# Rotary embedding of q and k redistributed: ACT evacuates PSUM, DVE multiplies by cosine, Pool multiplies by sine and adds

A Trainium2 kernel in raw Bass, reviewed for correctness before it was run.

## The reference

~~~python
import numpy as np
import jax
import jax.numpy as jnp
def _softmax(x, axis=-1):
    return jax.nn.softmax(x, axis=axis)
def _gelu(x):
    return jax.nn.gelu(x, approximate=True)
def _silu(x):
    return jax.nn.silu(x)
def _sigmoid(x):
    return jax.nn.sigmoid(x)
def _layernorm(x, axis=-1, eps=1e-05):
    m = jnp.mean(x, axis=axis, keepdims=True)
    v = jnp.var(x, axis=axis, keepdims=True)
    return (x - m) / jnp.sqrt(v + eps)
def _scatter_add(tgt, idx, src, axis=0):
    return tgt.at[idx].add(src)
def _segment_sum(src, seg, n):
    return jax.ops.segment_sum(src, seg, n)
kernel_name = 'mk_adaln_d1_jaxref_r8_02c83b'
def setup_inputs(seed: int=0):
    np.random.seed(seed)
    _w = jnp.asarray
    def _L0_attn_setup():
        import jax, jax.numpy as jnp
        import numpy as np
        H, KV, HD, HID = (32, 8, 128, 512)
        THETA, FACTOR, HI_FF, LO_FF, ORIG_MAX = (500000.0, 8.0, 4.0, 1.0, 1024)
        def _llama3_inv_freq():
            inv = 1.0 / THETA ** (np.arange(0, HD, 2, dtype=np.float64) / HD)
            wavelen = 2.0 * np.pi / inv
            low_wl = ORIG_MAX / LO_FF
            high_wl = ORIG_MAX / HI_FF
            smooth = (ORIG_MAX / wavelen - LO_FF) / (HI_FF - LO_FF)
            scaled = np.where(wavelen > low_wl, inv / FACTOR, inv)
            mid = (wavelen <= low_wl) & (wavelen >= high_wl)
            scaled = np.where(mid, (1 - smooth) * inv / FACTOR + smooth * inv, scaled)
            return scaled.astype(np.float32)
        def _rope_cos_sin(T):
            inv = _llama3_inv_freq()
            pos = np.arange(T, dtype=np.float32)
            freqs = pos[:, None] * inv[None, :]
            emb = np.concatenate([freqs, freqs], axis=-1)
            return (jnp.asarray(np.cos(emb)), jnp.asarray(np.sin(emb)))
        def _rotate_half(x):
            x1, x2 = jnp.split(x, 2, axis=-1)
            return jnp.concatenate([-x2, x1], axis=-1)
        key = jax.random.key(seed)
        ks = jax.random.split(key, 5)
        s = 1.0 / np.sqrt(HID)
        return {'x': jax.random.normal(ks[0], (1, 256, HID), jnp.float32), 'wq': jax.random.normal(ks[1], (HID, H * HD), jnp.float32) * s, 'wk': jax.random.normal(ks[2], (HID, KV * HD), jnp.float32) * s, 'wv': jax.random.normal(ks[3], (HID, KV * HD), jnp.float32) * s, 'wo': jax.random.normal(ks[4], (H * HD, HID), jnp.float32) * s}
    _L0_attn_in = _L0_attn_setup()
    def _L0_ffn_setup():
        import jax, jax.numpy as jnp
        import numpy as np
        M = 512
        K = 512
        def _make_2to4_mask(key, shape):
            scores = jax.random.normal(key, shape)
            g = scores.reshape(shape[0], shape[1] // 4, 4)
            rank = jnp.argsort(jnp.argsort(-jnp.abs(g), axis=-1), axis=-1)
            return (rank < 2).reshape(shape).astype(jnp.float32)
        key = jax.random.key(seed)
        k_x, k_w12, k_b12, k_w3, k_b3, k_m = jax.random.split(key, 6)
        x = jax.random.normal(k_x, (4, 256, K), dtype=jnp.float32)
        w12_dense = jax.random.normal(k_w12, (2 * M, K), dtype=jnp.float32) * (1.0 / np.sqrt(K))
        mask12 = _make_2to4_mask(k_m, (2 * M, K))
        w12 = w12_dense * mask12
        b12 = jax.random.normal(k_b12, (2 * M,), dtype=jnp.float32) * 0.01
        w3 = jax.random.normal(k_w3, (M, M), dtype=jnp.float32) * (1.0 / np.sqrt(M))
        b3 = jax.random.normal(k_b3, (M,), dtype=jnp.float32) * 0.01
        return {'x': x, 'w12': w12, 'b12': b12, 'w3': w3, 'b3': b3}
    _L0_ffn_in = _L0_ffn_setup()
    _L0_c = _w((lambda *s: np.random.randn(*s).astype(np.float32) * 0.05)(2, 512))
    _L0_wmod = _w((lambda *s: np.random.randn(*s).astype(np.float32) * 0.05)(512, 6 * 512) * 512 ** (-0.5))
    _d = {'L0_attn_x': _L0_attn_in['x'], 'L0_attn_wq': _L0_attn_in['wq'], 'L0_attn_wk': _L0_attn_in['wk'], 'L0_attn_wv': _L0_attn_in['wv'], 'L0_attn_wo': _L0_attn_in['wo'], 'L0_ffn_w12': _L0_ffn_in['w12'], 'L0_ffn_b12': _L0_ffn_in['b12'], 'L0_ffn_w3': _L0_ffn_in['w3'], 'L0_ffn_b3': _L0_ffn_in['b3'], 'L0_c': _L0_c, 'L0_wmod': _L0_wmod}
    _x0 = _d['L0_attn_x']
    _d['L0_attn_x'] = jax.random.normal(jax.random.fold_in(jax.random.key(seed), 1), (2, 512, 512), dtype=_x0.dtype)
    del _x0
    return _d
def reference(L0_attn_x, L0_attn_wq, L0_attn_wk, L0_attn_wv, L0_attn_wo, L0_ffn_w12, L0_ffn_b12, L0_ffn_w3, L0_ffn_b3, L0_c, L0_wmod):
    def _L0_attn_ref(x, wq, wk, wv, wo):
        import jax, jax.numpy as jnp
        import numpy as np
        H, KV, HD, HID = (32, 8, 128, 512)
        THETA, FACTOR, HI_FF, LO_FF, ORIG_MAX = (500000.0, 8.0, 4.0, 1.0, 1024)
        def _llama3_inv_freq():
            inv = 1.0 / THETA ** (np.arange(0, HD, 2, dtype=np.float64) / HD)
            wavelen = 2.0 * np.pi / inv
            low_wl = ORIG_MAX / LO_FF
            high_wl = ORIG_MAX / HI_FF
            smooth = (ORIG_MAX / wavelen - LO_FF) / (HI_FF - LO_FF)
            scaled = np.where(wavelen > low_wl, inv / FACTOR, inv)
            mid = (wavelen <= low_wl) & (wavelen >= high_wl)
            scaled = np.where(mid, (1 - smooth) * inv / FACTOR + smooth * inv, scaled)
            return scaled.astype(np.float32)
        def _rope_cos_sin(T):
            inv = _llama3_inv_freq()
            pos = np.arange(T, dtype=np.float32)
            freqs = pos[:, None] * inv[None, :]
            emb = np.concatenate([freqs, freqs], axis=-1)
            return (jnp.asarray(np.cos(emb)), jnp.asarray(np.sin(emb)))
        def _rotate_half(x):
            x1, x2 = jnp.split(x, 2, axis=-1)
            return jnp.concatenate([-x2, x1], axis=-1)
        B, T, _ = x.shape
        q = (x @ wq).reshape(B, T, H, HD).transpose(0, 2, 1, 3)
        k = (x @ wk).reshape(B, T, KV, HD).transpose(0, 2, 1, 3)
        v = (x @ wv).reshape(B, T, KV, HD).transpose(0, 2, 1, 3)
        cos, sin = _rope_cos_sin(T)
        q = q * cos + _rotate_half(q) * sin
        k = k * cos + _rotate_half(k) * sin
        rep = H // KV
        k = jnp.repeat(k, rep, axis=1)
        v = jnp.repeat(v, rep, axis=1)
        scores = jnp.einsum('bhtd,bhsd->bhts', q, k) * (1.0 / np.sqrt(HD))
        mask = jnp.tril(jnp.ones((T, T), dtype=bool))
        scores = jnp.where(mask, scores, -jnp.inf)
        att = jax.nn.softmax(scores, axis=-1)
        out = jnp.einsum('bhts,bhsd->bhtd', att, v)
        out = out.transpose(0, 2, 1, 3).reshape(B, T, H * HD)
        return out @ wo
    def _L0_ffn_ref(x, w12, b12, w3, b3):
        import jax, jax.numpy as jnp
        import numpy as np
        M = 512
        K = 512
        def _make_2to4_mask(key, shape):
            scores = jax.random.normal(key, shape)
            g = scores.reshape(shape[0], shape[1] // 4, 4)
            rank = jnp.argsort(jnp.argsort(-jnp.abs(g), axis=-1), axis=-1)
            return (rank < 2).reshape(shape).astype(jnp.float32)
        x12 = jnp.einsum('bsk,mk->bsm', x, w12) + b12
        x1, x2 = jnp.split(x12, 2, axis=-1)
        x4 = jax.nn.silu(x1) * x2
        return jnp.einsum('bsm,nm->bsn', x4, w3) + b3
    x = L0_attn_x
    mod = (_silu(L0_c) @ L0_wmod).reshape(L0_c.shape[0], 6, 1, -1)
    sa, ca, ga, sb, cb, gb = (mod[:, 0], mod[:, 1], mod[:, 2], mod[:, 3], mod[:, 4], mod[:, 5])
    ga = (2 * (ga >= 0) - 1) * jnp.maximum(jnp.abs(ga), 0.25)
    gb = (2 * (gb >= 0) - 1) * jnp.maximum(jnp.abs(gb), 0.25)
    h = _layernorm(x, axis=-1) * (1 + ca) + sa
    x = x + ga * _L0_attn_ref(h, L0_attn_wq, L0_attn_wk, L0_attn_wv, L0_attn_wo)
    h = _layernorm(x, axis=-1) * (1 + cb) + sb
    x = x + gb * _L0_ffn_ref(h, L0_ffn_w12, L0_ffn_b12, L0_ffn_w3, L0_ffn_b3)
    return x
_drawn_inputs = setup_inputs
def setup_inputs(seed=0):
    import zlib
    import numpy as np
    out = dict(_drawn_inputs(seed))
    spreads = {}
    factors = {'L0_ffn_b12': 31.663, 'L0_ffn_b3': 23.355}
    for name, (base, spread) in spreads.items():
        noise = np.random.default_rng([zlib.crc32(name.encode()), seed]).standard_normal(out[name].shape)
        drawn = base * np.exp(spread * noise) if base else spread * noise
        out[name] = jnp.asarray(drawn.astype(out[name].dtype))
    for name, factor in factors.items():
        out[name] = (out[name] * factor).astype(out[name].dtype)
    return out
~~~

## The kernel before

This version passed the check below.

Parts that the change does not touch are left out, as marked.

~~~python
import concourse.bass as bass
from concourse import mybir
from contextlib import ExitStack
import numpy as np
B, T, HID = 2, 512, 512
H, KV, HD = 32, 8, 128
FF = 512
P = 128
TT = T // P
KC = HID // P
REP = H // KV
STEPS = B * REP
EPS = 1e-5
SCALE = 1.0 / float(np.sqrt(HD))
MASKED = -1.0e30
LOWEST = -3.0e38
ROW_W = [P * (i + 1) for i in range(TT)]
ROW_AT = [sum(ROW_W[:i]) for i in range(TT)]
ROWS = sum(ROW_W)
COL_W = [T - P * j for j in range(TT)]
COL_AT = {0: 0, 1: COL_W[0], 3: COL_W[0] + COL_W[1], 2: COL_W[0] + COL_W[1] + COL_W[3]}
T_BANKS = [(0, T), (T, 2 * T), (2 * T, ROWS)]
def adaln_block(nc, x, wq, wk, wv, wo, w12, b12, w3, b3, c, wmod, cos_t, sin_t, mask_t, ident_t, out):
    f32, f32r, i32 = mybir.dt.float32, mybir.dt.float32r, mybir.dt.int32
    ALU, ACT = mybir.AluOpType, mybir.ActivationFunctionType
# ... lines 26 to 35 left out
    with st:
        def sb(name, shape, dt=f32):
            return st.enter_context(nc.sbuf_tensor(name, shape, dt))
        def sem(name):
            return st.enter_context(nc.semaphore(name))
# ... lines 41 to 53 left out
        with nc.sbuf_tensor("wmod_a", [P, KC, 2 * HID], f32) as wmod_a:
# ... lines 55 to 85 left out
        def bank(name):
            return st.enter_context(nc.psum_tensor(name, [P, 512], f32))
# ... lines 88 to 93 left out
        t_banks = [t_col0[:, :], t_col13[:, :], s_row1[:, T - COL_W[2]:T]]
        ln_banks = [[s_row1, s_row20, s_row3, t_col0], [t_col13, q_bank, o_bank, s_row1]]
        tables_in, x_in, c_in, wmod_in, wmod_b_in, b_in = (
            sem("tables_in"), [sem(f"x_in{b}") for b in range(B)], sem("c_in"), sem("wmod_in"),
            sem("wmod_b_in"), sem("b_in"))
        wq_in, wk_in, wv_in, wo_in = sem("wq_in"), sem("wk_in"), sem("wv_in"), sem("wo_in")
        wq_hi, wq_lo, wk_hi, wk_lo = sem("wq_hi"), sem("wq_lo"), sem("wk_hi"), sem("wk_lo")
        wv_hi, wv_lo, wo_hi, wo_lo = sem("wv_hi"), sem("wv_lo"), sem("wo_hi"), sem("wo_lo")
        dve_chain = sem("dve_chain")
        c_exped, c_ready, mod_made, mod_read, mod_ready = (
            sem("c_exped"), sem("c_ready"), sem("mod_made"), sem("mod_read"), sem("mod_ready"))
        moments_ready = sem("moments_ready")
        x_normed, x_turned, h_ready, h_hi, h_lo = (
            sem("x_normed"), sem("x_turned"), sem("h_ready"), sem("h_hi"), sem("h_lo"))
        k_proj, k_rot, k_sum, k_hi, k_lo = sem("k_proj"), sem("k_rot"), sem("k_sum"), sem("k_hi"), sem("k_lo")
        v_proj, v_copied, v_turned, v_hi, v_lo = (
            sem("v_proj"), sem("v_copied"), sem("v_turned"), sem("v_hi"), sem("v_lo"))
        q_proj, q_rot, q_sum, q_hi, q_lo = sem("q_proj"), sem("q_rot"), sem("q_sum"), sem("q_hi"), sem("q_lo")
        scores_ready, rows_maxed, negmax_ready, exp_done = (
            sem("scores_ready"), sem("rows_maxed"), sem("negmax_ready"), sem("exp_done"))
        inv_ready, probs_normed = sem("inv_ready"), sem("probs_normed")
        pT_turned, pT_hi, pT_lo = sem("pT_turned"), sem("pT_hi"), sem("pT_lo")
        attn_done, attn_hi, attn_lo = sem("attn_done"), sem("attn_hi"), sem("attn_lo")
        wo_made, wo_added = sem("wo_made"), sem("wo_added")
        w12_in, w3_in, f_turned, f_hi, f_lo = sem("w12_in"), sem("w3_in"), sem("f_turned"), sem("f_hi"), sem("f_lo")
        gate_wide, gate_turned, gate_copied = sem("gate_wide"), sem("gate_turned"), sem("gate_copied")
        xr_in = [sem(f"xr_in{i}") for i in range(2)]
        x_used, x1_normed, h2_turned, h2_ready, h2_hi, h2_lo = (
            sem("x_used"), sem("x1_normed"), sem("h2_turned"), sem("h2_ready"), sem("h2_hi"), sem("h2_lo"))
        b3_in, up_made, e_made, u_made, x4_made, x4_hi, x4_lo = (
            sem("b3_in"), sem("up_made"), sem("e_made"), sem("u_made"), sem("x4_made"), sem("x4_hi"), sem("x4_lo"))
# ... lines 125 to 129 left out
        v_flat = [v[:, :, :, :].rearrange("p b i d -> p b (i d)") for v in v_s]
        def x4_at(part, b, mc):
            if b == 1:
                return wo_s[part][:, mc, :]
# ... lines 134 to 140 left out
        PARTS = [(0, 0), (0, 1), (1, 0)]
# ... lines 142 to 162 left out
        def _(sp):
            for b in range(B):
                sp.dma_start(acc[:, TT * b:TT * (b + 1), :], x_tiles[:, TT * b:TT * (b + 1), :]).then_inc(x_in[b], 16)
                if b == 0:
                    sp.dma_start(wmod_a[:, :, :], wmod_v[:, :, 0:2 * HID]).then_inc(wmod_in, 16)
            sp.dma_start(wk_raw[:, :, :], wk_v[:, :, 0:HD]).then_inc(wk_in, 16)
            sp.dma_start(wq_raw[:, :, :], wq_v[:, :, 0:REP * HD]).then_inc(wq_in, 16)
            sp.dma_start(wv_raw[:, :, :], wv_v[:, :, 0:HD]).then_inc(wv_in, 16)
            sp.wait_ge(x_turned, B * KC)
            sp.dma_start(wmod_b, wmod_v[:, :, 2 * HID:4 * HID]).then_inc(wmod_b_in, 16)
# ... lines 173 to 175 left out
            def next_weights(g):
                need(sp, wk_lo, 1, g, 1)
                sp.dma_start(wk_raw[:, :, :], wk_v[:, :, bass.ds((g + 1) * HD, HD)]).then_inc(wk_in, 16)
                need(sp, wq_lo, REP, g, REP)
                sp.dma_start(wq_raw[:, :, :], wq_v[:, :, bass.ds((g + 1) * (REP * HD), REP * HD)]).then_inc(wq_in, 16)
                need(sp, wv_lo, 1, g, 1)
                sp.dma_start(wv_raw[:, :, :], wv_v[:, :, bass.ds((g + 1) * HD, HD)]).then_inc(wv_in, 16)
                need(sp, wo_lo, REP, g, REP)
                sp.dma_start(wo_raw[:, :, :], wo_v[:, bass.ds((g + 1) * REP, REP), :]).then_inc(wo_in, 16)
# ... lines 185 to 207 left out
        def _(pe):
# ... lines 209 to 213 left out
            def modulation(slab, first, count, dst):
# ... lines 215 to 218 left out
                last.then_inc(mod_made, 1)
            def project_k(g, b, m_off):
                need(pe, wk_lo, 1, g, m_off // 2 + 1)
                product(x_bank[:, :], lambda a, k: wk_s[a][:, k, :],
                        lambda a, k: hT[a][:, k, b * T:(b + 1) * T], range(KC)).then_inc(k_proj, 1)
            def project_v(g, b, m_off):
                need(pe, wv_lo, 1, g, m_off // 2 + 1)
                product(x_bank[:, :], lambda a, k: wv_s[a][:, k, :],
                        lambda a, k: hT[a][:, k, b * T:(b + 1) * T], range(KC)).then_inc(v_proj, 1)
            def turn_v(g, m_off):
                need(pe, v_copied, 2, g, m_off + 1)
                for i in range(TT):
                    last = pe.transpose(x_bank[:, i * P:(i + 1) * P], vT[:, i * P:(i + 1) * P], ident[:, :])
                last.then_inc(v_turned, 1)
            def project_q(g, j):
                ahead, b, h = head(j)
                need(pe, q_rot, STEPS, g, j)
                need(pe, wq_lo, REP, g, REP * ahead + h + 1)
                product(q_bank[:, :], lambda a, k: wq_s[a][:, h, k, :],
                        lambda a, k: hT[a][:, k, b * T:(b + 1) * T], range(KC)).then_inc(q_proj, 1)
            def scores(g, j):
                _, b, h = head(j)
                need(pe, q_lo, STEPS, g, j + 1)
                if h == 0:
                    need(pe, k_lo, 2, g, b + 1)
                need(pe, rows_maxed, 3 * STEPS, g, 3 * j)
                need(pe, pT_lo, 3 * STEPS, g, 3 * (j - 1))
# ... lines 246 to 283 left out
            def group(g, first=False, last=False):
                for j in range(STEPS):
                    scores(g, j)
                    if not (first and j == 0):
                        turn_probs(g, j - 1)
                    if not (last and j + 2 >= STEPS):
                        project_q(g, j + 2)
                    if j == 0:
                        if first:
                            need(pe, v_lo, 2, g, 1)
                        else:
                            need(pe, v_lo, 2, g, 1)
                        project_k(g, 1, 1)
                    if j in (1, 2) and not first:
                        if j == 1:
                            need(pe, k_rot, 2, g, 2)
                        free_x_after_wo(g, STEPS * 0 - TT + 2 * (j - 1))
                        project_out(g, 1, 2 * (j - 1), x_bank[:, :], g_off=-1)
                    if first and j == 2:
                        need(pe, k_rot, 2, g, 2)
                        pe.wait_ge(wmod_b_in, 16)
                        modulation(wmod_b, 2 * KC, 2 * KC, x_bank)
                        pe.wait_ge(wmod_in, 32)
                        modulation(wmod_a, 4 * KC, 2 * KC, x_bank)
                    if j == 3:
                        if first:
                            pe.wait_ge(mod_read, 2)
                        else:
                            free_x_after_wo(g, 0)
                        project_v(g, 1, 1)
                    if j == 4 and not last:
                        need(pe, v_lo, 2, g, 2)
                        project_k(g, 0, 2)
                    if j in (5, 6):
                        if j == 5 and not last:
                            need(pe, k_rot, 2, g, 3)
                        if j == 5 and last:
                            need(pe, v_lo, 2, g, 2)
                        free_x_after_wo(g, 2 * (j - 5))
                        project_out(g, 0, 2 * (j - 5), x_bank[:, :])
                    if j == 7 and not last:
                        free_x_after_wo(g, TT)
                        project_v(g, 0, 2)
                    if not (first and j == 0):
                        attend(g, j - 1)
                    if j in (1, 2) and not first:
                        free_x_after_wo(g, -TT + 2 * (j - 1) + 1)
                        project_out(g, 1, 2 * (j - 1) + 1, x_bank[:, :], g_off=-1)
                    if j == 3:
                        turn_v(g, 1)
                    if j in (5, 6):
                        free_x_after_wo(g, 2 * (j - 5) + 1)
                        project_out(g, 0, 2 * (j - 5) + 1, x_bank[:, :])
                    if j == 7 and not last:
                        turn_v(g, 2)
                    if j == 7 and last:
                        free_x_after_wo(g, TT)
                        need(pe, q_rot, STEPS, g, STEPS)
            pe.wait_ge(tables_in, 64)
            pe.wait_ge(c_ready, 1)
            pe.wait_ge(wmod_in, 16)
            modulation(wmod_a, 0, KC, x_bank)
            modulation(wmod_a[:, :, HID:2 * HID], KC, KC, x_bank)
            for b in range(B):
                pe.wait_ge(x_normed, TT * (b + 1))
                for k in range(KC):
                    if b == 1 and k == KC - 1:
                        pe.wait_ge(h_ready, 1)
                    for i in range(TT):
                        last = pe.transpose(ln_banks[b][k][:, i * P:(i + 1) * P],
                                            acc[:, TT * b + i, k * P:(k + 1) * P], ident[:, :])
                    last.then_inc(x_turned, 1)
            pe.wait_ge(mod_read, 1)
            pe.wait_ge(h_lo, KC)
            project_k(0, 0, 0)
            pe.wait_ge(h_ready, B * KC)
            project_q(0, 0)
            pe.wait_ge(k_rot, 1)
            project_v(0, 0, 0)
            project_q(0, 1)
            turn_v(0, 0)
            pe.wait_ge(h_lo, B * KC)
            group(0, first=True)
            with pe.Fori(1, KV - 1) as g:
                group(g)
            group(KV - 1, last=True)
            turn_probs(KV - 1, STEPS - 1, final=True)
            def turn_f(u, src):
                if u >= 2:
                    pe.wait_ge(f_lo, u - 1)
# ... lines 374 to 419 left out
                    product(h2_banks[i][:, :], lambda a, m: x4_at(a, b, m)[:, i * P:(i + 1) * P],
                            lambda a, m: w3T[a][:, m, :], range(FF // P)).then_inc(down_made, 1)
        @block.vector
        def _(dve):
            chain = [0]
            def link(ins):
                chain[0] += 1
                ins.then_inc(dve_chain, 1)
                dve.wait_ge(dve_chain, chain[0])
            half = HD // 2
            def rotate(src, cos_part, sin_part):
                nc.vector.tensor_tensor(cos_part, src[:, :], cos_sb[:, :], ALU.mult)
                nc.vector.tensor_tensor(sin_part[0:half, :], src[half:HD, :], sin_sb[half:HD, :], ALU.mult)
                return nc.vector.tensor_tensor(sin_part[half:HD, :], src[0:half, :], sin_sb[0:half, :], ALU.mult)
            def rotate_k(g, m_off):
                need(dve, k_lo, 2, g, m_off)
                need(dve, k_proj, 2, g, m_off + 1)
                rotate(x_bank, k_tmp[:, 0, :], k_tmp[:, 1, :]).then_inc(k_rot, 1)
            def rotate_q(g, j):
                need(dve, q_lo, STEPS, g, j - 1)
                need(dve, q_proj, STEPS, g, j + 1)
                rotate(q_bank, q_tmp[:, j % 2, 0, :], q_tmp[:, j % 2, 1, :]).then_inc(q_rot, 1)
            def maxima(g, j):
                s = j % 2
                need(dve, pT_turned, 3 * STEPS, g, 3 * (j - 1))
                for k, tiles in enumerate(((1,), (2, 0), (3,))):
                    need(dve, scores_ready, 3 * STEPS, g, 3 * j + k + 1)
                    nc.vector.memset(wait_mark[:, s, k:k + 1], 0.0)
                    for i in tiles:
                        last = nc.vector.tensor_tensor_reduce(
                            probs[:, s, ROW_AT[i]:ROW_AT[i] + ROW_W[i]], s_out[i], mask_sb[:, T - ROW_W[i]:T],
                            1.0, LOWEST, ALU.add, ALU.max, row_max[:, s, i:i + 1])
                    last.then_inc(rows_maxed, 1)
                need(dve, rows_maxed, 3 * STEPS, g, 3 * j + 3)
                nc.vector.tensor_scalar(neg_max[:, s, :], row_max[:, s, :], -SCALE, None, ALU.mult).then_inc(negmax_ready, 1)
            def normalise(g, j):
                s = j % 2
                need(dve, exp_done, STEPS, g, j + 1)
# ... lines 458 to 468 left out
            def attn_low(g, j):
                need(dve, attn_hi, STEPS, g, j + 1)
                s = j % STEPS
                nc.vector.tensor_tensor(attn[1][:, s, :], o_bank[:, :], attn[0][:, s, :].bitcast(f32),
                                        ALU.subtract).then_inc(attn_lo, 1)
            def v_low(g, b, m_off):
                need(dve, v_hi, 2, g, m_off + 1)
                nc.vector.tensor_tensor(v_flat[1][:, b, :], x_bank[:, :], v_flat[0][:, b, :].bitcast(f32),
                                        ALU.subtract).then_inc(v_lo, 1)
            def add_out(g, w, w_off, first=False, src=None):
                src = x_bank if src is None else src
                need(dve, wo_made, STEPS, g, w_off + 1)
                if first:
                    nc.vector.tensor_copy(acc[:, w, :], src[:, :]).then_inc(wo_added, 1)
                else:
                    nc.vector.tensor_tensor(acc[:, w, :], src[:, :], acc[:, w, :], ALU.add).then_inc(wo_added, 1)
            def group(g, first=False, last=False):
                for j in range(STEPS):
                    maxima(g, j)
                    if not (first and j == 0):
                        probs_low(g, j - 1)
                    if not (last and j + 2 >= STEPS):
                        rotate_q(g, j + 2)
                    normalise(g, j)
                    if j == 0:
                        rotate_k(g, 1)
                    if j == 4 and not last:
                        rotate_k(g, 2)
                    if j in (1, 2) and not first:
                        add_out(g, TT + 2 * (j - 1), -TT + 2 * (j - 1))
                    if j in (5, 6):
                        add_out(g, 2 * (j - 5), 2 * (j - 5), first=first)
                    if first and j == 2:
                        dve.wait_ge(mod_made, 4)
                        nc.vector.tensor_copy(mod[:, 2 * KC:6 * KC, :].rearrange("p m b -> p (m b)"),
                                              x_bank[:, 4 * KC:12 * KC]).then_inc(mod_read, 1)
                        dve.wait_ge(mod_read, 2)
                        nc.vector.memset(acc[:, TT:2 * TT, :], 0.0)
                        nc.vector.tensor_scalar(one_plus[:, KC:2 * KC, :], mod[:, 4 * KC:5 * KC, :], 1.0, None, ALU.add)
                        for a, m in enumerate((2, 5)):
                            src = mod[:, m * KC:(m + 1) * KC, :]
                            sign = gate_sign[:, a * KC:(a + 1) * KC, :]
                            size = gate[:, a * KC:(a + 1) * KC, :]
                            link(nc.vector.tensor_scalar(sign, src, 0.0, 2.0, ALU.is_ge, ALU.mult))
                            link(nc.vector.tensor_scalar(sign, sign, -1.0, None, ALU.add))
                            link(nc.vector.tensor_tensor(size, src, sign, ALU.mult))
                            link(nc.vector.tensor_scalar(size, size, 0.25, None, ALU.max))
# ... lines 516 to 524 left out
                    if j == 7 and not last:
                        v_low(g, 0, 2)
            def layer_norm_stats(w, src):
                link(nc.vector.bn_stats(stats[:, w, :], src))
                nc.vector.bn_aggr(moments[:, w, :], stats[:, w, :]).then_inc(moments_ready, 1)
# ... lines 530 to 542 left out
            link(nc.vector.reciprocal(c_silu[:, :, :], c_exp[:, :, :]))
            nc.vector.tensor_tensor(c_silu[:, :, :], c_silu[:, :, :], cT[:, :, :], ALU.mult).then_inc(c_ready, 1)
            def norm_x(b):
                dve.wait_ge(x_in[b], 16)
# ... lines 547 to 549 left out
                for w in range(TT * b, TT * (b + 1)):
                    nc.vector.tensor_scalar(acc[:, w, :], acc[:, w, :], moments[:, w, 0:1], rstd[:, w, :],
                                            ALU.subtract, ALU.mult).then_inc(x_normed, 1)
            def modulate_x(b):
                for k in range(KC):
                    u = KC * b + k
                    dve.wait_ge(x_turned, u + 1)
                    if u >= 2:
                        dve.wait_ge(h_lo, u - 1)
                    nc.vector.tensor_scalar(k_tmp[:, u % 2, :], ln_banks[b][k][:, :], one_plus[:, k, b:b + 1],
                                            mod[:, k, b:b + 1], ALU.mult, ALU.add).then_inc(h_ready, 1)
            norm_x(0)
            norm_x(1)
            dve.wait_ge(mod_made, 2)
            nc.vector.tensor_copy(mod[:, 0:2 * KC, :].rearrange("p m b -> p (m b)"),
                                  x_bank[:, 0:4 * KC]).then_inc(mod_read, 1)
            dve.wait_ge(mod_read, 1)
            link(nc.vector.tensor_scalar(one_plus[:, 0:KC, :], mod[:, KC:2 * KC, :], 1.0, None, ALU.add))
            modulate_x(0)
            modulate_x(1)
            dve.wait_ge(h_lo, B * KC)
            rotate_k(0, 0)
            rotate_q(0, 0)
            rotate_q(0, 1)
            v_low(0, 0, 0)
            group(0, first=True)
            with dve.Fori(1, KV - 1) as g:
                group(g)
            group(KV - 1, last=True)
            probs_low(KV - 1, STEPS - 1)
            def f_low(u):
                dve.wait_ge(f_hi, u + 1)
                dst, bnk = f_place(u), (q_bank, x_bank)[u % 2]
                nc.vector.tensor_tensor(dst[1], bnk[:, :], dst[0].bitcast(f32), ALU.subtract).then_inc(f_lo, 1)
            for u in range(KC):
# ... lines 585 to 602 left out
            def second_norm(b):
                for w in range(TT * b, TT * (b + 1)):
                    link(nc.vector.tensor_tensor(acc[:, w, :], acc[:, w, :], gate_w[0][b], ALU.mult))
                    dve.wait_ge(xr_in[w % 2], 16 * (w // 2 + 1))
                    nc.vector.tensor_tensor(acc[:, w, :], acc[:, w, :], x_ring[w % 2], ALU.add).then_inc(x_used, 1)
                    dve.wait_ge(x_used, w + 1)
                    layer_norm_stats(w, acc[:, w, :])
                norm_scale(b, TT * (B + b + 1))
                for w in range(TT * b, TT * (b + 1)):
                    if b == 1:
                        dve.wait_ge(h2_turned, KC)
                    nc.vector.tensor_scalar(xn2[:, w % TT, :], acc[:, w, :], moments[:, w, 0:1], rstd[:, w, :],
                                            ALU.subtract, ALU.mult).then_inc(x1_normed, 1)
            def modulate_x1(b):
                for k in range(KC):
# ... lines 618 to 621 left out
                    nc.vector.tensor_scalar(h2_tmp[:, u % 2, :], h2_banks[k][:, :], one_plus[:, KC + k, b:b + 1],
                                            mod[:, 3 * KC + k, b:b + 1], ALU.mult, ALU.add).then_inc(h2_ready, 1)
            def gate_up(b):
                for m in range(FF // P):
# ... lines 626 to 634 left out
                    nc.vector.scalar_tensor_tensor(out=r, in0=x2b[:, :], scalar=b12T[:, KC + m:KC + m + 1], in1=e,
                                                   op0=ALU.add, op1=ALU.mult).then_inc(x4_made, 1)
            def finish(b):
                for i in range(TT):
# ... lines 639 to 642 left out
                    link(nc.vector.tensor_tensor(tmp, tmp, gate_w[1][b], ALU.mult))
                    nc.vector.tensor_tensor(acc[:, w, :], acc[:, w, :], tmp, ALU.add).then_inc(y_made, 1)
            second_norm(0)
            modulate_x1(0)
# ... lines 647 to 653 left out
        def _(act):
            def split_hi(dst, src, done):
                nc.scalar.activation(dst, src, ACT.Copy).then_inc(done, 1)
            def wq_high(g, h, g_off):
                need(act, wq_in, 16, g, 16 * (g_off + 1))
# ... lines 659 to 678 left out
                    split_hi(pT[0][:, lo:hi], t_banks[k], pT_hi)
            def exponents(g, j):
                s = j % 2
                need(act, negmax_ready, STEPS, g, j + 1)
                for i in range(TT):
                    span = probs[:, s, ROW_AT[i]:ROW_AT[i] + ROW_W[i]]
                    last = nc.scalar.activation(span, span, ACT.Exp, bias=neg_max[:, s, i:i + 1], scale=SCALE,
                                                accum_out=row_sum[:, s, i:i + 1])
                last.then_inc(exp_done, 1)
            def q_high(g, j):
                need(act, scores_ready, 3 * STEPS, g, 3 * (j - 1))
                need(act, q_sum, STEPS, g, j + 1)
                split_hi(qT[0][:, j % 2, :], q_tmp[:, j % 2, 0, :], q_hi)
            def k_high(g, b, m_off):
                need(act, scores_ready, 3 * STEPS, g, 3 * REP * (m_off - 1))
                need(act, k_sum, 2, g, m_off + 1)
                split_hi(kT[0][:, b, :], k_tmp[:, 0, :], k_hi)
            def v_copy(g, m_off):
                need(act, v_turned, 2, g, m_off)
                need(act, v_proj, 2, g, m_off + 1)
                split_hi(vT[:, :], x_bank[:, :], v_copied)
            def v_high(g, b, m_off):
                need(act, attn_done, STEPS, g, REP * (m_off - 1))
                need(act, v_turned, 2, g, m_off + 1)
                split_hi(v_flat[0][:, b, :], x_bank[:, :], v_hi)
            def attn_high(g, j):
                need(act, attn_done, STEPS, g, j + 1)
                if j >= 0:
                    need(act, wo_made, STEPS, g, TT * (j // REP - 1))
                split_hi(attn[0][:, j % STEPS, :], o_bank[:, :], attn_hi)
            def group(g, first=False, last=False):
                for j in range(STEPS):
                    if not (first and j == 0):
                        probs_high(g, j - 1)
                    exponents(g, j)
                    if not (last and j + 2 >= STEPS):
                        q_high(g, j + 2)
                    if j == 3:
                        v_copy(g, 1)
                    if j == 7 and not last:
                        v_copy(g, 2)
                    if not (first and j == 0):
                        attn_high(g, j - 1)
                    if j == 0:
                        k_high(g, 1, 1)
                    if j == 4 and not last:
                        k_high(g, 0, 2)
                    if j == 3:
                        v_high(g, 1, 1)
                    if j == 7 and not last:
                        v_high(g, 0, 2)
                    if j == 1 and not last:
                        wk_high(g, 1)
                    if j == 5 and not last:
                        wv_high(g, 1)
                    if 3 <= j <= 6 and not last:
                        wq_high(g, j - 3, 1)
                    if j in (3, 4):
# ... lines 737 to 740 left out
            for dst, src in ((ident, ident_t), (cos_sb, cos_t), (sin_sb, sin_t), (mask_sb, mask_t)):
                act.dma_start(dst[:, :], src).then_inc(tables_in, 16)
            act.dma_start(b12T[:, :], b12.rearrange("(m p) -> p m", p=P), allow_slow_non_contiguous=True).then_inc(b_in, 16)
            act.wait_ge(c_in, 32)
            nc.scalar.activation(c_exp[:, :, :], cT[:, :, :], ACT.Exp, scale=-1.0).then_inc(c_exped, 1)
            act.wait_ge(b_in, 16)
            nc.scalar.activation(neg_b1[:, :], b12T[:, 0:KC], ACT.Copy, scale=-1.0)
            wk_high(0, 0)
            for u in range(B * KC):
                if u == KC:
                    wq_high(0, 0, 0)
                b, k = u // KC, u % KC
                act.wait_ge(h_ready, u + 1)
                split_hi(hT[0][:, k, b * T:(b + 1) * T], k_tmp[:, u % 2, :], h_hi)
            wv_high(0, 0)
            for h in range(1, REP):
                wq_high(0, h, 0)
            k_high(0, 0, 0)
            q_high(0, 0)
            v_copy(0, 0)
            q_high(0, 1)
            v_high(0, 0, 0)
            group(0, first=True)
            with act.Fori(1, KV - 1) as g:
                group(g)
            group(KV - 1, last=True)
            probs_high(KV - 1, STEPS - 1)
            def f_high(u):
                act.wait_ge(f_turned, u + 1)
                split_hi(f_place(u)[0], (q_bank, x_bank)[u % 2][:, :], f_hi)
            for u in range(KC):
                f_high(u)
# ... lines 773 to 798 left out
        def _(pool):
            def split_lo(dst, src, hi, done):
                nc.gpsimd.tensor_tensor(dst, src, hi.bitcast(f32), ALU.subtract).then_inc(done, 1)
            def wq_low(g, h, g_off):
                need(pool, wq_hi, REP, g, REP * g_off + h + 1)
                split_lo(wq_s[1][:, h, :, :], wq_raw[:, :, h * HD:(h + 1) * HD], wq_s[0][:, h, :, :], wq_lo)
            def wk_low(g, g_off):
                need(pool, wk_hi, 1, g, g_off + 1)
                split_lo(wk_s[1][:, :, :], wk_raw[:, :, :], wk_s[0][:, :, :], wk_lo)
            def wv_low(g, g_off):
                need(pool, wv_hi, 1, g, g_off + 1)
                split_lo(wv_s[1][:, :, :], wv_raw[:, :, :], wv_s[0][:, :, :], wv_lo)
            def wo_low(g, r):
                need(pool, wo_hi, REP, g, r + 1)
                split_lo(wo_s[1][:, r, :], wo_raw[:, r, :], wo_s[0][:, r, :], wo_lo)
            def q_add(g, j):
                need(pool, q_rot, STEPS, g, j + 1)
                s = j % 2
                nc.gpsimd.tensor_tensor(q_tmp[:, s, 0, :], q_tmp[:, s, 0, :], q_tmp[:, s, 1, :], ALU.add).then_inc(q_sum, 1)
            def q_low(g, j):
                need(pool, q_hi, STEPS, g, j + 1)
                split_lo(qT[1][:, j % 2, :], q_tmp[:, j % 2, 0, :], qT[0][:, j % 2, :], q_lo)
            def k_add(g, m_off):
                need(pool, k_rot, 2, g, m_off + 1)
                nc.gpsimd.tensor_tensor(k_tmp[:, 0, :], k_tmp[:, 0, :], k_tmp[:, 1, :], ALU.add).then_inc(k_sum, 1)
            def k_low(g, b, m_off):
                need(pool, k_hi, 2, g, m_off + 1)
                split_lo(kT[1][:, b, :], k_tmp[:, 0, :], kT[0][:, b, :], k_lo)
            def group(g, first=False, last=False):
                for j in range(STEPS):
                    if not (last and j + 2 >= STEPS):
                        q_add(g, j + 2)
                        q_low(g, j + 2)
                    if j == 0:
                        k_add(g, 1)
                        k_low(g, 1, 1)
                    if j == 4 and not last:
                        k_add(g, 2)
                        k_low(g, 0, 2)
                    if j == 1 and not last:
                        wk_low(g, 1)
                    if j == 5 and not last:
                        wv_low(g, 1)
                    if 3 <= j <= 6 and not last:
                        wq_low(g, j - 3, 1)
                    if j in (3, 4):
                        for r in range(2 * (j - 3), 2 * (j - 3) + 2):
                            wo_low(g, r)
            wk_low(0, 0)
            for u in range(B * KC):
                if u == KC:
                    wq_low(0, 0, 0)
                b, k = u // KC, u % KC
                pool.wait_ge(h_hi, u + 1)
                at = slice(b * T, (b + 1) * T)
                split_lo(hT[1][:, k, at], k_tmp[:, u % 2, :], hT[0][:, k, at], h_lo)
            wv_low(0, 0)
            for h in range(1, REP):
                wq_low(0, h, 0)
            k_add(0, 0)
            k_low(0, 0, 0)
            q_add(0, 0)
            q_low(0, 0)
            q_add(0, 1)
            q_low(0, 1)
            group(0, first=True)
            with pool.Fori(1, KV - 1) as g:
                group(g)
            group(KV - 1, last=True)
            for b in range(B):
                for k in range(KC):
                    u = KC * b + k
                    pool.wait_ge(h2_hi, u + 1)
                    split_lo(h2T[1][:, REP * b + k, :], h2_tmp[:, u % 2, :], h2T[0][:, REP * b + k, :], h2_lo)
                for m in range(FF // P):
                    u = TT * b + m
                    pool.wait_ge(x4_hi, u + 1)
                    split_lo(x4_at(1, b, m), up_tmp[u % 2][1], x4_at(0, b, m), x4_lo)
def rope_tables():
    theta, factor, hi_ff, lo_ff, orig_max = 500000.0, 8.0, 4.0, 1.0, 1024
    inv = 1.0 / theta ** (np.arange(0, HD, 2, dtype=np.float64) / HD)
    wavelen = 2.0 * np.pi / inv
    smooth = (orig_max / wavelen - lo_ff) / (hi_ff - lo_ff)
    scaled = np.where(wavelen > orig_max / lo_ff, inv / factor, inv)
    mid = (wavelen <= orig_max / lo_ff) & (wavelen >= orig_max / hi_ff)
    scaled = np.where(mid, (1 - smooth) * inv / factor + smooth * inv, scaled).astype(np.float32)
    freqs = np.arange(T, dtype=np.float32)[:, None] * scaled[None, :]
    cos, sin = np.cos(freqs).T, np.sin(freqs).T
    return (np.ascontiguousarray(np.concatenate([cos, cos])).astype(np.float32),
            np.ascontiguousarray(np.concatenate([sin, -sin])).astype(np.float32))
def causal_mask():
    mask = np.zeros((P, T), np.float32)
    mask[:, T - P:][np.triu_indices(P, 1)] = MASKED
    return mask
_INS = ['L0_attn_x', 'L0_attn_wq', 'L0_attn_wk', 'L0_attn_wv', 'L0_attn_wo', 'L0_ffn_w12', 'L0_ffn_b12',
        'L0_ffn_w3', 'L0_ffn_b3', 'L0_c', 'L0_wmod']
def kernel(**inputs):
    import concourse.bacc as _bacc
    from concourse.bass_utils import run_bass_kernel_spmd as _run
    nc = _bacc.Bacc("TRN2", target_bir_lowering=False, num_devices=1)
    cos, sin = rope_tables()
    given = [(n, np.ascontiguousarray(inputs[n])) for n in _INS]
    given += [("rope_cos", cos), ("rope_sin", sin), ("causal_mask", causal_mask()),
              ("identity", np.eye(P, dtype=np.float32))]
    arrays, args = {}, []
    for name, a in given:
        arrays[f"in_{name}_dram"] = a
        args.append(nc.dram_tensor(f"in_{name}_dram", a.shape, mybir.dt.from_np(a.dtype), kind="ExternalInput").ap())
    args.append(nc.dram_tensor("out_dram", (B, T, HID), mybir.dt.float32, kind="ExternalOutput").ap())
# ... lines 908 to 911 left out
~~~

## The change

The change takes the rotary step's PSUM reads off the vector engine. ACT copies each projected q or k tile out of its bank twice, once straight and once with the two 64-partition halves exchanged, and then frees the bank for the tensor engine. DVE multiplies the straight copy by the cosine table in place, while Pool multiplies the exchanged copy by a re-signed sine table and adds the two. The k split moves one step later and the q split to the end of its step, so that no engine waits directly on work just handed over.

~~~diff
--- before.py
+++ after.py
@@ -104,12 +104,14 @@
             sem("c_exped"), sem("c_ready"), sem("mod_made"), sem("mod_read"), sem("mod_ready"))
         moments_ready = sem("moments_ready")
         x_normed, x_turned, h_ready, h_hi, h_lo = (
             sem("x_normed"), sem("x_turned"), sem("h_ready"), sem("h_hi"), sem("h_lo"))
-        k_proj, k_rot, k_sum, k_hi, k_lo = sem("k_proj"), sem("k_rot"), sem("k_sum"), sem("k_hi"), sem("k_lo")
+        k_proj, k_copied, k_cos, k_sin, k_sum, k_hi, k_lo = (
+            sem("k_proj"), sem("k_copied"), sem("k_cos"), sem("k_sin"), sem("k_sum"), sem("k_hi"), sem("k_lo"))
         v_proj, v_copied, v_turned, v_hi, v_lo = (
             sem("v_proj"), sem("v_copied"), sem("v_turned"), sem("v_hi"), sem("v_lo"))
-        q_proj, q_rot, q_sum, q_hi, q_lo = sem("q_proj"), sem("q_rot"), sem("q_sum"), sem("q_hi"), sem("q_lo")
+        q_proj, q_copied, q_cos, q_sin, q_sum, q_hi, q_lo = (
+            sem("q_proj"), sem("q_copied"), sem("q_cos"), sem("q_sin"), sem("q_sum"), sem("q_hi"), sem("q_lo"))
         scores_ready, rows_maxed, negmax_ready, exp_done = (
             sem("scores_ready"), sem("rows_maxed"), sem("negmax_ready"), sem("exp_done"))
         inv_ready, probs_normed = sem("inv_ready"), sem("probs_normed")
         pT_turned, pT_hi, pT_lo = sem("pT_turned"), sem("pT_hi"), sem("pT_lo")
@@ -231,9 +233,9 @@
                     last = pe.transpose(x_bank[:, i * P:(i + 1) * P], vT[:, i * P:(i + 1) * P], ident[:, :])
                 last.then_inc(v_turned, 1)
             def project_q(g, j):
                 ahead, b, h = head(j)
-                need(pe, q_rot, STEPS, g, j)
+                need(pe, q_copied, STEPS, g, j)
                 need(pe, wq_lo, REP, g, REP * ahead + h + 1)
                 product(q_bank[:, :], lambda a, k: wq_s[a][:, h, k, :],
                         lambda a, k: hT[a][:, k, b * T:(b + 1) * T], range(KC)).then_inc(q_proj, 1)
             def scores(g, j):
@@ -295,13 +297,13 @@
                             need(pe, v_lo, 2, g, 1)
                         project_k(g, 1, 1)
                     if j in (1, 2) and not first:
                         if j == 1:
-                            need(pe, k_rot, 2, g, 2)
+                            need(pe, k_copied, 2, g, 2)
                         free_x_after_wo(g, STEPS * 0 - TT + 2 * (j - 1))
                         project_out(g, 1, 2 * (j - 1), x_bank[:, :], g_off=-1)
                     if first and j == 2:
-                        need(pe, k_rot, 2, g, 2)
+                        need(pe, k_copied, 2, g, 2)
                         pe.wait_ge(wmod_b_in, 16)
                         modulation(wmod_b, 2 * KC, 2 * KC, x_bank)
                         pe.wait_ge(wmod_in, 32)
                         modulation(wmod_a, 4 * KC, 2 * KC, x_bank)
@@ -315,9 +317,9 @@
                         need(pe, v_lo, 2, g, 2)
                         project_k(g, 0, 2)
                     if j in (5, 6):
                         if j == 5 and not last:
-                            need(pe, k_rot, 2, g, 3)
+                            need(pe, k_copied, 2, g, 3)
                         if j == 5 and last:
                             need(pe, v_lo, 2, g, 2)
                         free_x_after_wo(g, 2 * (j - 5))
                         project_out(g, 0, 2 * (j - 5), x_bank[:, :])
@@ -337,9 +339,9 @@
                     if j == 7 and not last:
                         turn_v(g, 2)
                     if j == 7 and last:
                         free_x_after_wo(g, TT)
-                        need(pe, q_rot, STEPS, g, STEPS)
+                        need(pe, q_copied, STEPS, g, STEPS)
             pe.wait_ge(tables_in, 64)
             pe.wait_ge(c_ready, 1)
             pe.wait_ge(wmod_in, 16)
             modulation(wmod_a, 0, KC, x_bank)
@@ -357,9 +359,9 @@
             pe.wait_ge(h_lo, KC)
             project_k(0, 0, 0)
             pe.wait_ge(h_ready, B * KC)
             project_q(0, 0)
-            pe.wait_ge(k_rot, 1)
+            pe.wait_ge(k_copied, 1)
             project_v(0, 0, 0)
             project_q(0, 1)
             turn_v(0, 0)
             pe.wait_ge(h_lo, B * KC)
@@ -425,21 +427,15 @@
             def link(ins):
                 chain[0] += 1
                 ins.then_inc(dve_chain, 1)
                 dve.wait_ge(dve_chain, chain[0])
-            half = HD // 2
-            def rotate(src, cos_part, sin_part):
-                nc.vector.tensor_tensor(cos_part, src[:, :], cos_sb[:, :], ALU.mult)
-                nc.vector.tensor_tensor(sin_part[0:half, :], src[half:HD, :], sin_sb[half:HD, :], ALU.mult)
-                return nc.vector.tensor_tensor(sin_part[half:HD, :], src[0:half, :], sin_sb[0:half, :], ALU.mult)
-            def rotate_k(g, m_off):
-                need(dve, k_lo, 2, g, m_off)
-                need(dve, k_proj, 2, g, m_off + 1)
-                rotate(x_bank, k_tmp[:, 0, :], k_tmp[:, 1, :]).then_inc(k_rot, 1)
-            def rotate_q(g, j):
-                need(dve, q_lo, STEPS, g, j - 1)
-                need(dve, q_proj, STEPS, g, j + 1)
-                rotate(q_bank, q_tmp[:, j % 2, 0, :], q_tmp[:, j % 2, 1, :]).then_inc(q_rot, 1)
+            def cosine_k(g, m_off):
+                need(dve, k_copied, 2, g, m_off + 1)
+                nc.vector.tensor_tensor(k_tmp[:, 0, :], k_tmp[:, 0, :], cos_sb[:, :], ALU.mult).then_inc(k_cos, 1)
+            def cosine_q(g, j):
+                need(dve, q_copied, STEPS, g, j + 1)
+                part = q_tmp[:, j % 2, 0, :]
+                nc.vector.tensor_tensor(part, part, cos_sb[:, :], ALU.mult).then_inc(q_cos, 1)
             def maxima(g, j):
                 s = j % 2
                 need(dve, pT_turned, 3 * STEPS, g, 3 * (j - 1))
                 for k, tiles in enumerate(((1,), (2, 0), (3,))):
@@ -486,19 +482,19 @@
                 for j in range(STEPS):
                     maxima(g, j)
                     if not (first and j == 0):
                         probs_low(g, j - 1)
+                    normalise(g, j)
                     if not (last and j + 2 >= STEPS):
-                        rotate_q(g, j + 2)
-                    normalise(g, j)
-                    if j == 0:
-                        rotate_k(g, 1)
-                    if j == 4 and not last:
-                        rotate_k(g, 2)
+                        cosine_q(g, j + 2)
                     if j in (1, 2) and not first:
                         add_out(g, TT + 2 * (j - 1), -TT + 2 * (j - 1))
                     if j in (5, 6):
                         add_out(g, 2 * (j - 5), 2 * (j - 5), first=first)
+                    if j == 0:
+                        cosine_k(g, 1)
+                    if j == 4 and not last:
+                        cosine_k(g, 2)
                     if first and j == 2:
                         dve.wait_ge(mod_made, 4)
                         nc.vector.tensor_copy(mod[:, 2 * KC:6 * KC, :].rearrange("p m b -> p (m b)"),
                                               x_bank[:, 4 * KC:12 * KC]).then_inc(mod_read, 1)
@@ -566,12 +562,11 @@
             dve.wait_ge(mod_read, 1)
             link(nc.vector.tensor_scalar(one_plus[:, 0:KC, :], mod[:, KC:2 * KC, :], 1.0, None, ALU.add))
             modulate_x(0)
             modulate_x(1)
-            dve.wait_ge(h_lo, B * KC)
-            rotate_k(0, 0)
-            rotate_q(0, 0)
-            rotate_q(0, 1)
+            cosine_k(0, 0)
+            cosine_q(0, 0)
+            cosine_q(0, 1)
             v_low(0, 0, 0)
             group(0, first=True)
             with dve.Fori(1, KV - 1) as g:
                 group(g)
@@ -684,8 +679,21 @@
                     span = probs[:, s, ROW_AT[i]:ROW_AT[i] + ROW_W[i]]
                     last = nc.scalar.activation(span, span, ACT.Exp, bias=neg_max[:, s, i:i + 1], scale=SCALE,
                                                 accum_out=row_sum[:, s, i:i + 1])
                 last.then_inc(exp_done, 1)
+            half = HD // 2
+            def copy_turned(src, plain, swapped):
+                nc.scalar.activation(plain, src[:, :], ACT.Copy)
+                nc.scalar.activation(swapped[0:half, :], src[half:HD, :], ACT.Copy)
+                return nc.scalar.activation(swapped[half:HD, :], src[0:half, :], ACT.Copy)
+            def q_copy(g, j):
+                need(act, q_lo, STEPS, g, j - 1)
+                need(act, q_proj, STEPS, g, j + 1)
+                copy_turned(q_bank, q_tmp[:, j % 2, 0, :], q_tmp[:, j % 2, 1, :]).then_inc(q_copied, 1)
+            def k_copy(g, m_off):
+                need(act, k_lo, 2, g, m_off)
+                need(act, k_proj, 2, g, m_off + 1)
+                copy_turned(x_bank, k_tmp[:, 0, :], k_tmp[:, 1, :]).then_inc(k_copied, 1)
             def q_high(g, j):
                 need(act, scores_ready, 3 * STEPS, g, 3 * (j - 1))
                 need(act, q_sum, STEPS, g, j + 1)
                 split_hi(qT[0][:, j % 2, :], q_tmp[:, j % 2, 0, :], q_hi)
@@ -711,19 +719,25 @@
                     if not (first and j == 0):
                         probs_high(g, j - 1)
                     exponents(g, j)
                     if not (last and j + 2 >= STEPS):
-                        q_high(g, j + 2)
+                        q_copy(g, j + 2)
+                    if j == 1:
+                        k_high(g, 1, 1)
+                    if j == 5 and not last:
+                        k_high(g, 0, 2)
+                    if j == 0:
+                        k_copy(g, 1)
+                    if j == 4 and not last:
+                        k_copy(g, 2)
                     if j == 3:
                         v_copy(g, 1)
                     if j == 7 and not last:
                         v_copy(g, 2)
                     if not (first and j == 0):
                         attn_high(g, j - 1)
-                    if j == 0:
-                        k_high(g, 1, 1)
-                    if j == 4 and not last:
-                        k_high(g, 0, 2)
+                    if not (last and j + 2 >= STEPS):
+                        q_high(g, j + 2)
                     if j == 3:
                         v_high(g, 1, 1)
                     if j == 7 and not last:
                         v_high(g, 0, 2)
@@ -754,13 +768,17 @@
                 split_hi(hT[0][:, k, b * T:(b + 1) * T], k_tmp[:, u % 2, :], h_hi)
             wv_high(0, 0)
             for h in range(1, REP):
                 wq_high(0, h, 0)
+            act.wait_ge(h_lo, B * KC)
+            k_copy(0, 0)
+            q_copy(0, 0)
+            v_copy(0, 0)
             k_high(0, 0, 0)
+            q_copy(0, 1)
             q_high(0, 0)
-            v_copy(0, 0)
+            v_high(0, 0, 0)
             q_high(0, 1)
-            v_high(0, 0, 0)
             group(0, first=True)
             with act.Fori(1, KV - 1) as g:
                 group(g)
             group(KV - 1, last=True)
@@ -810,32 +828,42 @@
                 split_lo(wv_s[1][:, :, :], wv_raw[:, :, :], wv_s[0][:, :, :], wv_lo)
             def wo_low(g, r):
                 need(pool, wo_hi, REP, g, r + 1)
                 split_lo(wo_s[1][:, r, :], wo_raw[:, r, :], wo_s[0][:, r, :], wo_lo)
-            def q_add(g, j):
-                need(pool, q_rot, STEPS, g, j + 1)
-                s = j % 2
-                nc.gpsimd.tensor_tensor(q_tmp[:, s, 0, :], q_tmp[:, s, 0, :], q_tmp[:, s, 1, :], ALU.add).then_inc(q_sum, 1)
+            def q_turn(g, j):
+                a, b = q_tmp[:, j % 2, 0, :], q_tmp[:, j % 2, 1, :]
+                need(pool, q_copied, STEPS, g, j + 1)
+                nc.gpsimd.tensor_tensor(b, b, sin_sb[:, :], ALU.mult).then_inc(q_sin, 1)
+                need(pool, q_sin, STEPS, g, j + 1)
+                need(pool, q_cos, STEPS, g, j + 1)
+                nc.gpsimd.tensor_tensor(a, a, b, ALU.add).then_inc(q_sum, 1)
             def q_low(g, j):
                 need(pool, q_hi, STEPS, g, j + 1)
                 split_lo(qT[1][:, j % 2, :], q_tmp[:, j % 2, 0, :], qT[0][:, j % 2, :], q_lo)
-            def k_add(g, m_off):
-                need(pool, k_rot, 2, g, m_off + 1)
-                nc.gpsimd.tensor_tensor(k_tmp[:, 0, :], k_tmp[:, 0, :], k_tmp[:, 1, :], ALU.add).then_inc(k_sum, 1)
+            def k_turn(g, m_off):
+                a, b = k_tmp[:, 0, :], k_tmp[:, 1, :]
+                need(pool, k_copied, 2, g, m_off + 1)
+                nc.gpsimd.tensor_tensor(b, b, sin_sb[:, :], ALU.mult).then_inc(k_sin, 1)
+                need(pool, k_sin, 2, g, m_off + 1)
+                need(pool, k_cos, 2, g, m_off + 1)
+                nc.gpsimd.tensor_tensor(a, a, b, ALU.add).then_inc(k_sum, 1)
             def k_low(g, b, m_off):
                 need(pool, k_hi, 2, g, m_off + 1)
                 split_lo(kT[1][:, b, :], k_tmp[:, 0, :], kT[0][:, b, :], k_lo)
             def group(g, first=False, last=False):
                 for j in range(STEPS):
                     if not (last and j + 2 >= STEPS):
-                        q_add(g, j + 2)
+                        q_turn(g, j + 2)
+                    if j == 1:
+                        k_low(g, 1, 1)
+                    if j == 5 and not last:
+                        k_low(g, 0, 2)
+                    if j == 0:
+                        k_turn(g, 1)
+                    if j == 4 and not last:
+                        k_turn(g, 2)
+                    if not (last and j + 2 >= STEPS):
                         q_low(g, j + 2)
-                    if j == 0:
-                        k_add(g, 1)
-                        k_low(g, 1, 1)
-                    if j == 4 and not last:
-                        k_add(g, 2)
-                        k_low(g, 0, 2)
                     if j == 1 and not last:
                         wk_low(g, 1)
                     if j == 5 and not last:
                         wv_low(g, 1)
@@ -854,13 +882,13 @@
                 split_lo(hT[1][:, k, at], k_tmp[:, u % 2, :], hT[0][:, k, at], h_lo)
             wv_low(0, 0)
             for h in range(1, REP):
                 wq_low(0, h, 0)
-            k_add(0, 0)
+            k_turn(0, 0)
+            q_turn(0, 0)
             k_low(0, 0, 0)
-            q_add(0, 0)
             q_low(0, 0)
-            q_add(0, 1)
+            q_turn(0, 1)
             q_low(0, 1)
             group(0, first=True)
             with pool.Fori(1, KV - 1) as g:
                 group(g)
@@ -884,9 +912,9 @@
     scaled = np.where(mid, (1 - smooth) * inv / factor + smooth * inv, scaled).astype(np.float32)
     freqs = np.arange(T, dtype=np.float32)[:, None] * scaled[None, :]
     cos, sin = np.cos(freqs).T, np.sin(freqs).T
     return (np.ascontiguousarray(np.concatenate([cos, cos])).astype(np.float32),
-            np.ascontiguousarray(np.concatenate([sin, -sin])).astype(np.float32))
+            np.ascontiguousarray(np.concatenate([-sin, sin])).astype(np.float32))
 def causal_mask():
     mask = np.zeros((P, T), np.float32)
     mask[:, T - P:][np.triu_indices(P, 1)] = MASKED
     return mask
~~~

## The check

The check is the build for the chip, then a run in the instruction-level simulator with its race detector on. The run must end, and the outputs must be finite and agree with the reference within bounds. The ways it can end:

A. it passes
B. a data race: two accesses to the same memory (SBUF, PSUM or DRAM) that nothing orders, a PSUM bank conflict among them
C. a semaphore race: a wait that different increments can meet, or an increment or clear that is not ordered with a wait and can change what the wait sees
D. deadlock or hang: instructions wait on each other for ever, whether the build finds the cycle, the simulator stops, or the run times out
E. NaN or inf turns up in an output or on the way
F. wrong values: finite, but they differ from the reference by more than the check allows
G. a read of memory that was never written or still holds another tile's data, or an access out of bounds
H. the build refuses the kernel: no space, an operand or instruction that the hardware rules do not allow, or a check of the builder such as low-precision accumulation
I. the chip stops the program with an error

## The review, before the run

**Rotation arithmetic.** `swapped[0:half]` holds the upper half and `swapped[half:HD]` the lower. The table is now `[-sin, sin]`, so Pool's product is −x2·sin on top and x1·sin below, which is rotate_half times sin. The old code indexed the table by source half, so flipping the concatenation is the matching change. The cosine table is symmetric. All of this stays fp32, with the same products and sum as before.

**q_bank.** PE writes and only ACT reads. `need(pe, q_copied, STEPS, g, j)` before projection j waits for the copy of tile j−1. Copies total 2 + 7·8 + 6 = 64, which meets the final `need(pe, q_copied, STEPS, g, STEPS)` at g=7. The earlier use as a layer-norm bank is closed by PE's `wait_ge(h_ready, B * KC)`.

**x_bank.** k copies total 1 + 7·2 + 1 = 16. PE's waits for 2g+2 (j=1, or j=2 in the first group) and 2g+3 (j=5) match the copies at j=0 and j=4. The start-up `wait_ge(k_copied, 1)` precedes `project_v`. No DVE reader of k remains in this bank. The v and wo users keep their own waits.

**q_tmp.**
- `q_copy(j)` waits for q_lo 8g+j−1, which is `q_low(j-2)`, the last user of that slot.
- DVE and Pool both wait for q_copied 8g+j+1 and touch different halves.
- Pool waits on its own `q_sin` and on `q_cos` before the add.
- `q_high` waits for `q_sum`, and `q_low` for `q_hi`.

**k_tmp.** The chain is the same, with k_lo 2g+m_off guarding reuse. At start-up k_tmp is also the modulation scratch. DVE's removed `wait_ge(h_lo, B * KC)` reappears on ACT, and `cosine_k` inherits it through k_copied.

**One increment for three copies.** Only the last activation signals. `exponents` already relies on the same in-order completion on ACT.

**Tables on Pool.** Pool never waits for `tables_in` itself. It waits for k_copied or q_copied, which follow a PE projection, which follows `pe.wait_ge(tables_in, 64)`. That is ordered transitively.

**kT and qT overwrites.** `k_high(g,1,1)` at j=1 waits for all scores of the earlier group. `k_high(g,0,2)` at j=5 waits for 24g+12, which is scores 0–3. `q_high(j+2)` waits for scores through j. PE first needs the new k at j=4 or at j=0 of the next group, so the one-step delay fits.

**Deadlock, the least trusted place.**
- Start-up on ACT: `k_copy` needs only project_k. `v_copy` needs project_v, which needs k_copied. `q_copy(0,1)` needs project_q(0,1), which needs q_copied 1. `q_high(0,0)` needs Pool's first q sum. `v_high` needs turn_v, which PE issues after project_q(0,1).
- Start-up on Pool: `q_turn(0,0)` before `k_low` depends on nothing from `k_low`.
- Step 0: ACT's k_copy needs project_k, which needs v_lo from earlier. DVE's cosine_k and then Pool's k_turn follow. Nothing ACT does before k_copy waits on either.
- Step 1: `k_high` uses the sum from step 0. Pool's `q_turn(3)` waits for DVE's cosine after `normalise(1)`, which needs only ACT's exponents.
- `q_high(j+2)` now follows `attn_high(j-1)`. attend(j−1) needs pT_lo and x_bank releases, never this step's q_lo. scores(j+1) needs q_lo from step j−1.
- The last group skips q at j=6,7 and k at j≥4 on every engine alike.

**Operand rules.** ACT reads PSUM partitions 64–127 and writes SBUF 0–63, and the reverse. Both starts are on quadrant boundaries, and the old DVE code made the same shift. Pool touches only SBUF, as the Trainium skill's PSUM page requires. DVE's two SBUF inputs share a start partition. There are four more semaphores, with about ninety in view, against the 256 on the core, of which some are reserved.

**Residual risk.** The unseen tail may reuse the sine table or scratch memory. The last Pool read of sine precedes q_lo 64 and hence the last scores, so any tail wait behind PE covers it.

A 87%, B 4%, C 1%, D 3%, E 0.5%, F 1.5%, G 1%, H 1.5%, I 0.5%

Forecast: A

## The result

The version passed the check.

## Why

The pass shows that the build took the operands and the simulated run ended, with no race reported and values within bounds. The reasons below are read from the code. None of the slips named was run.

**Rotation arithmetic.** The old DVE code took the sine rows of the source half, as in `sin_part[0:half, :], src[half:HD, :], sin_sb[half:HD, :]`, from a table `[sin, -sin]`. Pool now takes the rows of the destination half, so the table becomes `np.concatenate([-sin, sin])`. The top still gets −x2·sin and the bottom x1·sin. Leaving the table alone would have reversed the sign of the sine term: finite but wrong values.

**Start-up use of `k_tmp`.** The modulation of h uses both `k_tmp` slots as scratch, and Pool reads them last. The first K projection asks `h_lo` for no more than 4, by `pe.wait_ge(h_lo, KC)`. ACT could therefore reach `k_copy(0, 0)` while Pool still read units 6 and 7, since DVE's write of unit 7 had waited only for `h_lo` 6. ACT's `act.wait_ge(h_lo, B * KC)` closes this with 8. Deleting the old DVE wait without adding it to ACT would have left these accesses unordered by any wait in view. `cosine_k` inherits the order through `k_copied`.

**Release of the banks.** ACT is now the only reader of a projected q or k tile in its bank, so PE waits for `q_copied` and `k_copied`. Q copies number 2 + 7·8 + 6 = 64, which `need(pe, q_copied, STEPS, g, STEPS)` reaches at g = 7. K copies number 1 + 7·2 + 1 = 16, which PE's 2g + 2 reaches at g = 7. Waiting on `q_cos` would also have ordered the reuse, but later, because `q_cos` follows `q_copied`.

**One increment for three activations.** Only the last part of `copy_turned` signals. `exponents` does the same with four activations in the version that passed before. The Trainium skill's page "PSUM — Partial Sum Buffer" calls the ScalarE queue strict FIFO.

**Three engines on one scratch pair.** After `q_copied`, DVE changes slot part 0 and Pool part 1, so they may run together. Pool's add waits for both `q_sin` and `q_cos`. Without the `q_cos` wait nothing would order the add after DVE's in-place multiply. The reuse wait on `q_lo` is enough, because `q_lo` follows `q_hi`, which follows `q_sum`, which follows both products.

**Moved positions.** K for batch 1 is copied at j = 0 and split at j = 1, and PE needs it at j = 4. K for the next group is copied at j = 4, split at j = 5, and needed at j = 0 of that group. `k_copy(g, 2)` at j = 4 needs `k_lo` 2g + 2, which Pool's j = 1 supplies. On ACT, `q_high(g, j + 2)` now follows `attn_high(g, j - 1)`, whose `attend` runs in the same PE step and needs nothing from that `q_high`. PE's first wait in view for that `q_lo` is at `scores` two steps on.

**Not settled.** The evidence is one pass and no run with a wait removed, so it does not show which waits are indispensable. The body of `need` is left out; the formula g·count + offset is inferred from its uses. The body of `attend` is left out too; that it does not wait for the later `q_high` is inferred from its role and from the run having ended. The gain in time is not shown.

## On a chip

The chip run is open: nothing shown has executed ACT's copies between partitions 64–127 and 0–63 on hardware. The new cosine multiply has two SBUF inputs while Pool also reads SBUF, which the Trainium skill's page "SBUF — State Buffer" describes as contention that blocks one of the two; that bears on speed, which the check does not measure. Both cosine inputs start at partition 0 in the code, so they share a quadrant.

## The review in hindsight

The forecast was right. The step that decided it was tracing who inherited each removed wait: "DVE's removed `wait_ge(h_lo, B * KC)` reappears on ACT, and `cosine_k` inherits it through k_copied". Together with the totals of 64 and 16 it answered two possible races, scratch reuse at start-up and bank release.

The deadlock part placed the moved calls step by step and found a producer in the same or an earlier step for the waits it named.

Two places were thinner than they read. For the operand rules the review leaned partly on "the old DVE code made the same shift", which is a precedent on another engine; the pass shows that the build and the simulator accept it on ACT. It also listed the links from `q_sin` and `q_cos` through `q_sum` and `q_hi` to `q_lo`, but did not say outright why the `k_lo` and `q_lo` reuse waits cover part 1 of the scratch, which `k_low` and `q_low` never read. The chain through `k_sum` and `q_sum` covers it, and stating that would have made the point complete.

## What to carry to other kernels

When a PSUM read moves from one engine to another, list every wait the old reader held and find where the new reader holds it, including start-up waits that protect scratch shared with an earlier phase. Recount the new release semaphore over prologue, loop and last trip against the final wait. If a half-swap moves to the other side of a multiply, check whether the table is indexed by source or by destination half. When a scratch slot has parts used by different engines, follow the reuse semaphore back to the last reader of every part.
